# A change to a kernel

A Trainium2 kernel in Tile for eight cores. Each change is traced through the code before it is run; then its result is given, and at the end why.

## The inputs

From the reference program:

~~~python
kernel_name = 'mk_xattn_ffn_d1_seqx_r8_5ba744'
~~~

The reference program's inputs, by name, type and shape, before any split over the cores:

~~~text
x: bfloat16 [16, 256, 128]
ctx_768: bfloat16 [16, 1601, 96]
L0_xattn_Wq: bfloat16 [128, 1024]
L0_xattn_Wk: bfloat16 [96, 1024]
L0_xattn_Wv: bfloat16 [96, 1024]
L0_xattn_Wo: bfloat16 [1024, 128]
L0_xattn_bo: bfloat16 [128]
L0_ffn_router_weight: bfloat16 [32, 128]
L0_ffn_router_bias: bfloat16 [32]
L0_ffn_gate_w: bfloat16 [32, 64, 128]
L0_ffn_up_w: bfloat16 [32, 64, 128]
L0_ffn_down_w: bfloat16 [32, 128, 64]
L0_ffn_shared_gate_w: bfloat16 [128, 128]
L0_ffn_shared_up_w: bfloat16 [128, 128]
L0_ffn_shared_down_w: bfloat16 [128, 128]
~~~

## The kernel

This version passes the check below.

~~~python
from contextlib import ExitStack
from concourse import bass, mybir
from concourse.bass import MemoryType
from concourse.kernels.custom_comms.mesh import tile_mesh_allgather_device
F32 = mybir.dt.float32
F16 = mybir.dt.float16
BF16 = mybir.dt.bfloat16
ALU = mybir.AluOpType
ACTF = mybir.ActivationFunctionType
ENG = mybir.EngineType
PSUM = MemoryType.PSUM
NK = 1601
NT = 13
TAIL = NK - 12 * 128
def input_shard_spec():
    s = ("core_a", "core_b", "hbm")
    return {"x": (s, None, None), "ctx_768": (s, None, None)}
class Background:
    def __init__(self):
        self.step = 0
        self.queue = []
        self.pe = self.dve = 0
        self.forced = False
    def add(self, name, gen, due):
        at = next((k for k, i in enumerate(self.queue) if i[3] > due), len(self.queue))
        self.queue.insert(at, [name, gen, self.step, due])
    def run_one(self, item):
        try:
            pe, dve, wait = next(item[1])
            item[2] = self.step + wait
            self.pe -= pe
            self.dve -= dve
        except StopIteration:
            self.queue.remove(item)
    def fill(self, pe, dve):
        self.pe = min(self.pe + pe, pe)
        self.dve = min(self.dve + dve, dve)
        while self.pe > 0 and self.dve > 0:
            item = next((i for i in self.queue if i[2] <= self.step), None)
            if item is None:
                return
            self.run_one(item)
    def finish(self, name=None):
        while self.queue and (name is None or any(i[0] == name for i in self.queue)):
            self.forced = True
            self.run_one(self.queue[0])
            self.forced = False
def kernel(tc, ins, outs):
    nc = tc.nc
    out = outs[0]
    x_d, ctx_d = ins["x"], ins["ctx_768"]
    with ExitStack() as es:
        cp = es.enter_context(tc.tile_pool(name="const", bufs=1))
        wp = es.enter_context(tc.tile_pool(name="work", bufs=3))
        kp = es.enter_context(tc.tile_pool(name="kt", bufs=3))
        pp = es.enter_context(tc.tile_pool(name="pt", bufs=4))
        dp = es.enter_context(tc.tile_pool(name="dr", bufs=1, space=MemoryType.DRAM))
        ps_s = es.enter_context(tc.tile_pool(name="ps_s", bufs=3, space=PSUM))
        ps_a = es.enter_context(tc.tile_pool(name="ps_a", bufs=2, space=PSUM))
        ps_m = es.enter_context(tc.tile_pool(name="ps_m", bufs=3, space=PSUM))
        es.enter_context(tc.manual_schedule(engines={ENG.PE, ENG.Activation, ENG.DVE, ENG.Pool}))
        vcopy, acopy = nc.vector.tensor_copy, nc.scalar.copy
        def mm_tile(shape, dt=F32):
            return ps_m.tile(shape, dt, tag="mm", name="mm")
        x_sb = cp.tile([128, 4, 128], BF16, name="x_sb")
        ctx_sb = cp.tile([128, 2, NT, 96], BF16, name="ctx_sb")
        wq_sb = cp.tile([128, 1024], BF16, name="wq_sb")
        wk_sb = cp.tile([96, 1024], BF16, name="wk_sb")
        wv_sb = cp.tile([96, 1024], BF16, name="wv_sb")
        wo_sb = cp.tile([128, 8, 128], BF16, name="wo_sb")
        bo_sb = cp.tile([128, 128], BF16, name="bo_sb")
        rb_sb = cp.tile([128, 32], BF16, name="rb_sb")
        rw_sb = cp.tile([32, 128], BF16, name="rw_sb")
        g_sb = cp.tile([128, 17, 128], BF16, name="g_sb")
        u_sb = cp.tile([128, 17, 128], BF16, name="u_sb")
        d_sb = cp.tile([128, 17, 128], BF16, name="d_sb")
        ld = nc.sync.dma_start
        xv = x_d[:, :, :].rearrange("b (p j) h -> p b (j h)", p=128)
        xs = x_sb[:].rearrange("p (b j) h -> p b (j h)", b=2)
        cv = [ctx_d[b, 0:1536, :].rearrange("(p j) c -> p j c", p=128) for b in range(2)]
        ld(out=xs[:, 0, :], in_=xv[:, 0, :])
        ld(out=wq_sb[:, 0:512], in_=ins["L0_xattn_Wq"][:, 0:512])
        ld(out=wk_sb[:, 0:512], in_=ins["L0_xattn_Wk"][:, 0:512])
        ld(out=ctx_sb[:, 0, 0:6, :], in_=cv[0][:, 0:6, :])
        ld(out=wv_sb[:], in_=ins["L0_xattn_Wv"][:, :])
        ld(out=ctx_sb[:, 0, 6:12, :], in_=cv[0][:, 6:12, :])
        ld(out=ctx_sb[0:TAIL, 0, 12, :], in_=ctx_d[0, 1536:NK, :])
        ld(out=wq_sb[:, 512:1024], in_=ins["L0_xattn_Wq"][:, 512:1024])
        ld(out=wk_sb[:, 512:1024], in_=ins["L0_xattn_Wk"][:, 512:1024])
        ld(out=xs[:, 1, :], in_=xv[:, 1, :])
        ld(out=ctx_sb[:, 1, 0:12, :], in_=cv[1])
        ld(out=ctx_sb[0:TAIL, 1, 12, :], in_=ctx_d[1, 1536:NK, :])
        ld(out=rw_sb[:], in_=ins["L0_ffn_router_weight"][:, :])
        ld(out=bo_sb[:], in_=ins["L0_xattn_bo"][:].partition_broadcast(128))
        ld(out=rb_sb[:], in_=ins["L0_ffn_router_bias"][:].partition_broadcast(128))
        ld(out=wo_sb[:], in_=ins["L0_xattn_Wo"][:, :].rearrange("(c p) d -> p c d", p=128))
        ld(out=g_sb[:, 0:16, :], in_=ins["L0_ffn_gate_w"][:, :, :].rearrange("(c k) i h -> (k i) c h", k=2))
        ld(out=u_sb[:, 0:16, :], in_=ins["L0_ffn_up_w"][:, :, :].rearrange("(c k) i h -> (k i) c h", k=2))
        ld(out=d_sb[:, 0:16, :].rearrange("p c (k i) -> p (c k) i", k=2),
           in_=ins["L0_ffn_down_w"][:, :, :].rearrange("e h i -> h e i"))
        ld(out=g_sb[:, 16, :], in_=ins["L0_ffn_shared_gate_w"][:, :])
        ld(out=u_sb[:, 16, :], in_=ins["L0_ffn_shared_up_w"][:, :])
        ld(out=d_sb[:, 16, :], in_=ins["L0_ffn_shared_down_w"][:, :])
        idb = cp.tile([128, 128], BF16, name="idb")
        idh = cp.tile([128, 128], F16, name="idh")
        idf = cp.tile([128, 128], F32, name="idf")
        warm = cp.tile([128, 512], BF16, name="warm")
        nc.vector.memset(warm[:], 0.0)
        nc.gpsimd.memset(idf[:], 0.0)
        nc.gpsimd.affine_select(out=idf[:], in_=idf[:], compare_op=ALU.not_equal, fill=1.0, base=0,
                                pattern=[[-1, 128]], channel_multiplier=1)
        nhalf = cp.tile([128, 4], F32, name="nhalf")
        nc.gpsimd.memset(nhalf[:], -0.5)
        vcopy(out=idb[:], in_=idf[:])
        vcopy(out=idh[:], in_=idf[:])
        wt = mm_tile([128, 512])
        for _ in range(7):
            nc.tensor.matmul(wt[:], warm[:, 0:128], warm[:], start=True, stop=True)
        def ln_stats(src, mv, t):
            st = wp.tile([128, 6], F32, name="st", tag="st")
            nc.vector.bn_stats(out=st[:], in_=src)
            nc.vector.bn_aggr(out=mv[:, t, :], in_=st[:])
        def ln_rstd(mv, rs, t0, t1):
            nc.vector.tensor_scalar(out=rs[:, t0:t1], in0=mv[:, t0:t1, 1], scalar1=1e-5, scalar2=None, op0=ALU.add)
            nc.gpsimd.tensor_tensor(out=rs[:, t0:t1], in0=rs[:, t0:t1], in1=nhalf[:, t0:t1], op=ALU.pow)
        def ln_apply(dst, src, mv, rs, t):
            nc.vector.tensor_scalar(out=dst, in0=src, scalar1=mv[:, t, 0:1], scalar2=rs[:, t:t + 1],
                                    op0=ALU.subtract, op1=ALU.mult)
        xn = cp.tile([128, 4, 128], F16, name="xn")
        xnT = cp.tile([128, 512], F16, name="xnT")
        mva = cp.tile([128, 4, 2], F32, name="mva")
        rsa = cp.tile([128, 4], F32, name="rsa")
        def ln1_stats(b):
            for t in (2 * b, 2 * b + 1):
                ln_stats(x_sb[:, t, :], mva, t)
            ln_rstd(mva, rsa, 2 * b, 2 * b + 2)
        def ln1_apply(b):
            for t in (2 * b, 2 * b + 1):
                ln_apply(xn[:, t, :], x_sb[:, t, :], mva, rsa, t)
        def ln1_tr(b, eng):
            pt = mm_tile([128, 256], F16)
            for i in range(2):
                nc.tensor.transpose(pt[:, i * 128:(i + 1) * 128], xn[:, 2 * b + i, :], idh[:])
            eng(out=xnT[:, b * 256:(b + 1) * 256], in_=pt[:])
        ctxT = cp.tile([96, 2, NK], BF16, name="ctxT")
        def ctx_transpose(b, j0, j1, eng):
            pt = mm_tile([96, 1024], BF16)
            for j in range(j0, j1):
                n = 128 if j < 12 else TAIL
                nc.tensor.transpose(pt[:, (j - j0) * 128:(j - j0) * 128 + n], ctx_sb[0:n, b, j, :],
                                    idb[0:n, 0:n])
            n = min(NK, j1 * 128) - j0 * 128
            eng(out=ctxT[:, b, j0 * 128:j0 * 128 + n], in_=pt[:, 0:n])
        wqT = cp.tile([128, 8, 128], BF16, name="wqT")
        wkT = cp.tile([128, 8, 96], BF16, name="wkT")
        Am = cp.tile([128, 16, 96], F16, name="Am")
        QP = cp.tile([96, 2, 16, 256], F16, name="QP")
        def a_tr(p0, p1, e1, e2):
            n = p1 - p0
            t1 = mm_tile([128, 4, 128], BF16)
            for p in range(p0, p1):
                nc.tensor.transpose(t1[:, p - p0, :], wq_sb[:, p * 128:(p + 1) * 128], idb[:])
            e1(out=wqT[:, p0:p1, :], in_=t1[:, 0:n, :])
            t2 = mm_tile([128, 4, 96], BF16)
            for p in range(p0, p1):
                nc.tensor.transpose(t2[:, p - p0, :], wk_sb[:, p * 128:(p + 1) * 128], idb[0:96, 0:96])
            e2(out=wkT[:, p0:p1, :], in_=t2[:, 0:n, :])
        def a_mm(p0, p1, e1, e2):
            n = p1 - p0
            ms = [mm_tile([128, 4, 96]) for _ in range(2)]
            for p in range(p0, p1):
                for sd in range(2):
                    o = sd * 64
                    nc.tensor.matmul(ms[sd][:, p - p0, :], wqT[o:o + 64, p, :], wkT[o:o + 64, p, :],
                                     start=True, stop=True)
            av = Am[:].rearrange("c (p s) d -> c p s d", s=2)
            for sd, e in enumerate((e1, e2)):
                e(out=av[:, p0:p1, sd, :], in_=ms[sd][:, 0:n, :])
        def q_proj(b, p, eng=None):
            m = mm_tile([96, 2, 256])
            for i in range(2):
                nc.tensor.matmul(m[:, i, :], Am[:, 2 * p + i, :], xnT[:, b * 256:(b + 1) * 256], start=True, stop=True)
            (eng or vcopy)(out=QP[:, b, 2 * p:2 * p + 2, :], in_=m[:])
        VT = {}
        def v_alloc(b, p):
            if b == 0:
                VT[b, p] = kp.tile([128, NT, 2, 65], F16, name="vt", tag="vt")
            else:
                VT[b, p] = cp.tile([128, NT, 2, 65], F16, name="vt1_%d" % p)
            nc.gpsimd.memset(VT[b, p][:, :, :, 64:65], 1.0)
        def v_proj(b, p, c, eng=None):
            v = VT[b, p]
            j0, j1 = 4 * c, min(4 * c + 4, NT)
            n = 128 if c < 3 else TAIL
            m = mm_tile([128, 4, 2, 64])
            for j in range(j0, j1):
                nc.tensor.matmul(m[0:n, j - j0, :, :], ctxT[:, b, j * 128:j * 128 + n],
                                 wv_sb[:, p * 128:(p + 1) * 128], start=True, stop=True)
            (eng or vcopy)(out=v[0:n, j0:j1, :, 0:64], in_=m[0:n, 0:j1 - j0, :, :])
        ln1_stats(0)
        a_tr(0, 1, acopy, acopy)
        a_mm(0, 1, acopy, acopy)
        ln1_apply(0)
        ln1_tr(0, vcopy)
        ctx_transpose(0, 0, 4, acopy)
        q_proj(0, 0, vcopy)
        sel = cp.tile([32, 2048], F16, name="sel")
        tiny = cp.tile([128, 32], F32, name="tiny")
        gs_t = [cp.tile([128, 8], F32, name="gs%d" % t) for t in range(4)]
        def late_consts():
            nc.gpsimd.memset(sel[:], 1.0)
            nc.gpsimd.affine_select(out=sel[:], in_=sel[:], compare_op=ALU.is_ge, fill=0.0, base=0,
                                    pattern=[[1, 2048]], channel_multiplier=-64)
            nc.gpsimd.affine_select(out=sel[:], in_=sel[:], compare_op=ALU.is_ge, fill=0.0, base=63,
                                    pattern=[[-1, 2048]], channel_multiplier=64)
            nc.gpsimd.iota(tiny[:], pattern=[[-1, 32]], base=0, channel_multiplier=0,
                           allow_small_or_imprecise_dtypes=True)
            nc.gpsimd.tensor_scalar(out=tiny[:], in0=tiny[:], scalar1=1e-20, scalar2=0.0, op0=ALU.mult, op1=ALU.add)
            for t in range(4):
                nc.gpsimd.memset(gs_t[t][:], -3e38)
        gT = cp.tile([128, 17, 128], BF16, name="gT")
        uT = cp.tile([128, 17, 128], BF16, name="uT")
        dT = cp.tile([128, 17, 128], BF16, name="dT")
        rwT = cp.tile([128, 32], F32, name="rwT")
        xb = cp.tile([128, 4, 128], F32, name="xb")
        rbf = cp.tile([128, 32], F32, name="rbf")
        def w_tr(src, dst, c0, c1):
            pt = mm_tile([128, 4, 128], BF16)
            for c in range(c0, c1):
                nc.tensor.transpose(pt[:, c - c0, :], src[:, c, :], idb[:])
            vcopy(out=dst[:, c0:c1, :], in_=pt[:, 0:c1 - c0, :])
        def small_prep():
            pt = mm_tile([128, 32], BF16)
            nc.tensor.transpose(pt[:], rw_sb[:], idb[0:32, 0:32])
            vcopy(out=rwT[:], in_=pt[:])
            for t in range(4):
                nc.gpsimd.tensor_tensor(out=xb[:, t, :], in0=x_sb[:, t, :], in1=bo_sb[:], op=ALU.add)
            nc.gpsimd.tensor_copy(out=rbf[:], in_=rb_sb[:])
        bg = Background()
        def g_q(b, p, eng=None):
            q_proj(b, p, eng)
            yield 262, 598, 0
        def g_v(b, p):
            v_alloc(b, p)
            for c in range(4):
                v_proj(b, p, c)
                yield (264, 598, 0) if c < 3 else (66, 200, 0)
        def g_start():
            v_alloc(0, 0)
            v_proj(0, 0, 0)
            yield 264, 598, 0
            ctx_transpose(0, 4, 8, vcopy)
            yield 264, 600, 0
            v_proj(0, 0, 1)
            yield 264, 598, 0
            ctx_transpose(0, 8, 13, vcopy)
            yield 330, 700, 0
            v_proj(0, 0, 2)
            yield 264, 598, 0
            v_proj(0, 0, 3)
            yield 66, 200, 0
        def g_a(p0, p1):
            a_tr(p0, p1, vcopy, vcopy)
            yield 100 * (p1 - p0), 800, 1
            a_mm(p0, p1, vcopy, vcopy)
            yield 100 * (p1 - p0), 800, 0
        def g_b1():
            ln1_stats(1)
            yield 0, 700, 3
            ln1_apply(1)
            yield 0, 400, 1
            ln1_tr(1, vcopy)
            yield 131, 330, 0
            for j0, j1 in ((0, 4), (4, 8), (8, 12), (12, 13)):
                ctx_transpose(1, j0, j1, vcopy)
                yield 264, 598, 0
        def g_w():
            late_consts()
            small_prep()
            yield 66, 200, 0
            for s, d in ((g_sb, gT), (u_sb, uT), (d_sb, dT)):
                for c0 in range(0, 17, 4):
                    w_tr(s, d, c0, min(17, c0 + 4))
                    yield 264, 598, 0
        OT = [cp.tile([128, 8, 128], F16, name="oT%d" % t) for t in range(4)]
        RL = cp.tile([128, 64], F32, name="RL")
        fin_a = cp.tile([128, 3, 128], BF16, name="fin_a")
        fin_b = cp.tile([128, 128], BF16, name="fin_b")
        rl_used = [0]
        class Unit:
            def __init__(self, b, tiles, p):
                self.b, self.tiles, self.p = b, tiles, p
                self.nq = len(tiles)
                self.w = 128 * self.nq
                self.per = 2 // self.nq
                self.q0 = (tiles[0] % 2) * 128
                self.steps = [list(range(j, min(j + self.per, 12))) for j in range(0, 12, self.per)] + [[12]]
                self.acc = None
                self.sims, self.pts = {}, {}
            def rows(self, i):
                return 128 if self.steps[i][0] < 12 else TAIL
            def sim(self, i):
                if i == 0:
                    bg.finish("q%d_%d" % (self.b, self.p))
                s = ps_s.tile([128, self.per, 2, self.w], F32, name="s", tag="s")
                n = self.rows(i)
                for k, j in enumerate(self.steps[i]):
                    nc.tensor.matmul(s[0:n, k, :, :], ctxT[:, self.b, j * 128:j * 128 + n],
                                     QP[:, self.b, 2 * self.p:2 * self.p + 2, self.q0:self.q0 + self.w],
                                     start=True, stop=True)
                self.sims[i] = s
            def exp(self, i):
                n, nj = self.rows(i), len(self.steps[i])
                pt = pp.tile([128, self.per, 2, self.w], BF16, name="pt", tag="pt")
                nc.scalar.activation(out=pt[0:n, 0:nj, :, :], in_=self.sims.pop(i)[0:n, 0:nj, :, :], func=ACTF.Exp,
                                     scale=0.125)
                self.pts[i] = pt
            def av(self, i):
                if self.acc is None:
                    if (self.b, self.p) != (0, 0):
                        bg.finish("v%d_%d" % (self.b, self.p))
                    self.acc = ps_a.tile([128, 4, 128], F32, name="acc", tag="acc")
                n, pt = self.rows(i), self.pts.pop(i)
                for k, j in enumerate(self.steps[i]):
                    for h in range(2):
                        for t in range(self.nq):
                            nc.tensor.matmul(self.acc[:, h * self.nq + t, 0:65], pt[0:n, k, h, t * 128:t * 128 + 128],
                                             VT[self.b, self.p][0:n, j, h, :],
                                             start=(j == 0 and h == 0 and t == 0), stop=(j == 12),
                                             skip_group_check=True)
                if i == len(self.steps) - 1:
                    self.norm()
            def norm(self):
                nq, ns = self.nq, 2 * self.nq
                rl = RL[:, rl_used[0]:rl_used[0] + ns]
                rl_used[0] += ns
                nc.vector.reciprocal(out=rl, in_=self.acc[:, 0:ns, 64])
                on = wp.tile([128, 2, 2, 64], F16, name="on", tag="on")
                nc.vector.tensor_tensor(
                    out=on[:, 0:nq, :, :].rearrange("q t h d -> q h t d"),
                    in0=self.acc[:, 0:ns, 0:64].rearrange("q (h t) d -> q h t d", t=nq),
                    in1=rl.rearrange("q (h t) -> q h t", t=nq).unsqueeze(3).to_broadcast([128, 2, nq, 64]),
                    op=ALU.mult)
                def g():
                    yield 0, 100, 1
                    tp = mm_tile([128, nq, 128], F16)
                    for i in range(nq):
                        nc.tensor.transpose(tp[:, i, :], on[:, i, :, :], idh[:])
                    for i, t in enumerate(self.tiles):
                        vcopy(out=OT[t][:, self.p, :], in_=tp[:, i, :])
                    yield 66 * nq, 200 * nq, 0
                bg.add("fin%d_%d" % (self.tiles[0], self.p), g(), -1)
        def post_bufs(nt, key):
            n = nt * 128
            return dict(
                key=key, nt=nt, n=n, routed=0,
                x1=cp.tile([128, nt, 128], F32, name="x1" + key),
                xn2=cp.tile([128, nt, 128], F32, name="xn2" + key),
                xnTf=cp.tile([128, n], F32, name="xnTf" + key),
                xnTh=cp.tile([128, n], F16, name="xnTh" + key),
                wT=cp.tile([32, n], F16, name="wT" + key),
                hid=cp.tile([128, 17, n], F16, name="hid" + key),
                mv=cp.tile([128, 2, 2], F32, name="mv" + key),
                rs=cp.tile([128, 2], F32, name="rs" + key))
        def wo_mm(y, t, c):
            nc.tensor.matmul(y, OT[t][:, c, :], wo_sb[:, c, :], start=(c == 0), stop=(c == 7))
        def x1_stats(B, i, t, y):
            nc.vector.tensor_tensor(out=B["x1"][:, i, :], in0=y, in1=xb[:, t, :], op=ALU.add)
            ln_stats(B["x1"][:, i, :], B["mv"], i)
        def x1_transpose(B):
            tp = mm_tile([128, 512])
            for i in range(B["nt"]):
                nc.tensor.transpose(tp[:, i * 128:(i + 1) * 128], B["xn2"][:, i, :], idf[:])
            return tp[:, 0:B["n"]]
        def g_wo(B, tiles):
            for i, t in enumerate(tiles):
                y = mm_tile([128, 128])
                for c in range(4):
                    wo_mm(y[:], t, c)
                yield 264, 0, 0
                for c in range(4, 8):
                    wo_mm(y[:], t, c)
                x1_stats(B, i, t, y[:])
                yield 264, 500, 0
            nt = len(tiles)
            ln_rstd(B["mv"], B["rs"], 0, nt)
            yield 0, 100, 2
            for i in range(nt):
                ln_apply(B["xn2"][:, i, :], B["x1"][:, i, :], B["mv"], B["rs"], i)
            yield 0, 200 * nt, 1
            tp = x1_transpose(B)
            vcopy(out=B["xnTh"][:], in_=tp)
            vcopy(out=B["xnTf"][:], in_=tp)
            yield 132 * nt, 400 * nt, 1
        def router_logits(B):
            lg = mm_tile([128, B["nt"], 32])
            for i in range(B["nt"]):
                nc.tensor.matmul(lg[:, i, :], B["xnTf"][:, i * 128:(i + 1) * 128], rwT[:], start=True, stop=True)
            return lg
        def router_exp(B, lg):
            sc = wp.tile([128, B["nt"], 32], F32, name="sc", tag="sc")
            nc.scalar.activation(out=sc[:], in_=lg[:], func=ACTF.Exp, scale=-1.0)
            return sc
        def router_pick(B, sc, t, scale):
            nt = B["nt"]
            def tl(name, shape, dt=F32):
                return wp.tile([128] + shape, dt, name=name, tag=name)
            v = nc.vector
            v.tensor_scalar(out=sc[:], in0=sc[:], scalar1=1.0, scalar2=None, op0=ALU.add)
            yield
            v.reciprocal(out=sc[:], in_=sc[:])
            yield
            sf = tl("sf", [nt, 32])
            v.tensor_tensor(out=sf[:], in0=sc[:], in1=rbf[:].unsqueeze(1).to_broadcast([128, nt, 32]), op=ALU.add)
            yield
            m8 = tl("m8", [nt, 4, 8])
            for i in range(nt):
                for g in range(4):
                    v.max(out=m8[:, i, g, :], in_=sf[:, i, g * 8:(g + 1) * 8])
            yield
            g8 = tl("g8", [nt, 8])
            for i in range(nt):
                v.tensor_tensor(out=gs_t[t + i][:, 0:4], in0=m8[:, i, :, 0], in1=m8[:, i, :, 1], op=ALU.add)
            yield
            for i in range(nt):
                v.max(out=g8[:, i, :], in_=gs_t[t + i][:])
            yield
            tm = tl("tm", [nt, 32])
            for i in range(nt):
                v.scalar_tensor_tensor(out=tm[:, i, :].rearrange("p (g e) -> p g e", g=4),
                                       in0=gs_t[t + i][:, 0:4].unsqueeze(2).to_broadcast([128, 4, 8]),
                                       scalar=g8[:, i, 1:2],
                                       in1=sf[:, i, :].rearrange("p (g e) -> p g e", g=4),
                                       op0=ALU.is_ge, op1=ALU.mult)
            yield
            v.tensor_tensor(out=tm[:], in0=tm[:], in1=tiny[:].unsqueeze(1).to_broadcast([128, nt, 32]), op=ALU.add)
            yield
            t8 = tl("t8", [nt, 8])
            for i in range(nt):
                v.max(out=t8[:, i, :], in_=tm[:, i, :])
            yield
            ws = tl("wsel", [nt, 32])
            sm = tl("sm", [nt])
            for i in range(nt):
                v.scalar_tensor_tensor(out=ws[:, i, :], in0=tm[:, i, :], scalar=t8[:, i, 3:4], in1=sc[:, i, :],
                                       op0=ALU.is_ge, op1=ALU.mult, accum_out=sm[:, i:i + 1])
            yield
            v.tensor_scalar(out=sm[:], in0=sm[:], scalar1=1e-20, scalar2=None, op0=ALU.add)
            yield
            v.reciprocal(out=sm[:], in_=sm[:])
            yield
            wh = tl("wh", [nt, 32], F16)
            for i in range(nt):
                v.tensor_scalar(out=wh[:, i, :], in0=ws[:, i, :], scalar1=sm[:, i:i + 1], scalar2=scale, op0=ALU.mult,
                                op1=ALU.mult)
            B["wh"] = wh
        def router_T(B, tp, eng):
            for i in range(B["nt"]):
                nc.tensor.transpose(tp[:, i * 128:(i + 1) * 128], B["wh"][:, i, :], idh[:])
            eng(out=B["wT"][:], in_=tp)
        def g_router(B, t):
            lg = router_logits(B)
            yield 100, 0, 1
            sc = router_exp(B, lg)
            yield 0, 0, 1
            for _ in router_pick(B, sc, t, 1.25):
                yield 0, 150 * B["nt"], 1
            yield 0, 150, 1
            tp = mm_tile([32, 512], F16)
            router_T(B, tp[:, 0:B["n"]], vcopy)
            nc.sync.dma_start(out=B["wd"][:], in_=B["wT"][:])
            wv_ = B["wd"][:].rearrange("(c k) n -> k c n", k=2)
            for k in range(2):
                nc.sync.dma_start(out=B["wb"][k * 64:(k + 1) * 64, :, :], in_=wv_[k].partition_broadcast(64))
            B["routed"] = bg.step + 9
            yield 66 * B["nt"], 330, 0
        def chunk_gu(g, u, B, c):
            nc.tensor.matmul(g, gT[:, c, :], B["xnTh"][:], start=True, stop=True)
            nc.tensor.matmul(u, uT[:, c, :], B["xnTh"][:], start=True, stop=True)
        def g_chunk(B, cs):
            n, m = B["n"], len(cs)
            gu = mm_tile([128, 2, m, n])
            for i, c in enumerate(cs):
                chunk_gu(gu[:, 0, i, :], gu[:, 1, i, :], B, c)
            yield n * m, 0, 1
            th = wp.tile([128, m, n], F32, name="th", tag="th")
            nc.scalar.activation(out=th[:], in_=gu[:, 0], func=ACTF.Tanh, scale=0.5)
            t1 = wp.tile([128, m, n], F32, name="t1", tag="t1")
            nc.vector.scalar_tensor_tensor(out=t1[:], in0=th[:], scalar=1.0, in1=gu[:, 0], op0=ALU.add, op1=ALU.mult)
            yield 0, m * n + 80, 0
            h = B["hid"][:, cs[0]:cs[0] + m, :]
            if cs == [16]:
                nc.vector.scalar_tensor_tensor(out=h, in0=t1[:], scalar=0.5, in1=gu[:, 1], op0=ALU.mult, op1=ALU.mult)
            else:
                nc.vector.tensor_tensor(out=h, in0=t1[:], in1=gu[:, 1], op=ALU.mult)
            yield 0, m * n + 80, 0
        def g_hid(B):
            while not B["routed"] or (B["routed"] > bg.step and not bg.forced):
                yield 0, 0, 1
            for c in range(0, 16, 4):
                nc.vector.tensor_tensor(out=B["hid"][:, c:c + 4, :], in0=B["hid"][:, c:c + 4, :],
                                        in1=B["wb"][:, c:c + 4, :], op=ALU.mult)
                yield 0, 2 * B["n"] + 66, 0
        def g_down(B, i, t):
            y = mm_tile([128, 128])
            for c in range(17):
                nc.tensor.matmul(y[:], B["hid"][:, c, i * 128:(i + 1) * 128], dT[:, c, :],
                                 start=(c == 0), stop=(c == 16))
                if c % 6 == 5:
                    yield 400, 0, 0
            nc.vector.tensor_tensor(out=fin_a[:, t, :], in0=y[:], in1=B["x1"][:, i, :], op=ALU.add)
            yield 330, 200, 0
        def add_post(tiles, key, due):
            B = post_bufs(len(tiles), key)
            B["wd"] = dp.tile([32, B["n"]], F16, name="wd" + key)
            B["wb"] = cp.tile([128, 16, B["n"]], F16, name="wb" + key)
            def g():
                yield from g_wo(B, tiles)
                bg.add("rt" + key, g_router(B, tiles[0]), -1)
                m = 256 // B["n"]
                yield from g_chunk(B, [16])
                for c in range(0, 16, m):
                    yield from g_chunk(B, list(range(c, c + m)))
                yield from g_hid(B)
                for i, t in enumerate(tiles):
                    yield from g_down(B, i, t)
                if key == "b1a":
                    gather_a()
            bg.add("post" + key, g(), due)
        def pe_warm(n):
            w = ps_a.tile([128, 512], F32, name="acc", tag="acc")
            for _ in range(n):
                nc.tensor.matmul(w[:], warm[:, 0:128], warm[:], start=True, stop=True)
        def tail_ffn(y, t):
            B = post_bufs(1, "t")
            x1_stats(B, 0, t, y)
            ln_rstd(B["mv"], B["rs"], 0, 1)
            ln_apply(B["xn2"][:, 0, :], B["x1"][:, 0, :], B["mv"], B["rs"], 0)
            pe_warm(6)
            tp = x1_transpose(B)
            acopy(out=B["xnTf"][:], in_=tp)
            vcopy(out=B["xnTh"][:], in_=tp)
            lg = router_logits(B)
            sc = router_exp(B, lg)
            pick = router_pick(B, sc, t, 2.5)
            G, W = {}, {}
            def gu(k):
                cs = [16] if k == 4 else list(range(4 * k, 4 * k + 4))
                m = len(cs)
                g = ps_s.tile([128, 4, 128], F32, name="s", tag="s")
                u = g[:, 1:2, :] if k == 4 else ps_m.tile([128, 4, 128], F32, name="mm", tag="mm")[:]
                for i, c in enumerate(cs):
                    nc.tensor.matmul(g[:, i, :], gT[:, c, :], B["xnTh"][:], start=True, stop=True)
                sg = wp.tile([128, 4, 128], F16, name="sg", tag="sg")
                for i, c in enumerate(cs):
                    nc.tensor.matmul(u[:, i, :], uT[:, c, :], B["xnTh"][:], start=True, stop=True)
                nc.scalar.activation(out=sg[:, 0:m, :], in_=g[:, 0:m, :], func=ACTF.Silu)
                G[k] = (cs, sg, u)
            def t2(k):
                cs, sg, u = G[k]
                m = len(cs)
                nc.vector.tensor_tensor(out=B["hid"][:, cs[0]:cs[0] + m, :], in0=sg[:, 0:m, :], in1=u, op=ALU.mult)
            def wb(k):
                w = ps_a.tile([128, 4, 128], F32, name="acc", tag="acc")
                for i in range(4):
                    c = 4 * k + i
                    nc.tensor.matmul(w[:, i, :], sel[:, c * 128:(c + 1) * 128], B["wT"][:], start=True, stop=True)
                W[k] = wp.tile([128, 4, 128], F16, name="wbt", tag="wbt", bufs=4)
                acopy(out=W[k][:], in_=w[:])
            def hid(k):
                h = B["hid"][:, 4 * k:4 * k + 4, :]
                nc.vector.tensor_tensor(out=h, in0=h, in1=W[k][:], op=ALU.mult)
            gu(4)
            gu(0)
            gu(1)
            pe_warm(3)
            for _ in range(8):
                next(pick)
            t2(4)
            next(pick)
            t2(0)
            next(pick)
            t2(1)
            for _ in pick:
                pass
            gu(2)
            tp = ps_a.tile([32, 512], F16, name="acc", tag="acc")
            router_T(B, tp[:, 0:128], vcopy)
            t2(2)
            yd = ps_s.tile([128, 128], F32, name="s", tag="s")
            def down(k):
                for c in G[k][0]:
                    nc.tensor.matmul(yd[:], B["hid"][:, c, :], dT[:, c, :], start=(c == 16), stop=(c == 15))
            wb(0)
            wb(1)
            gu(3)
            down(4)
            hid(0)
            wb(2)
            hid(1)
            t2(3)
            wb(3)
            down(0)
            hid(2)
            down(1)
            hid(3)
            down(2)
            down(3)
            nc.vector.tensor_tensor(out=fin_b[:], in0=yd[:], in1=B["x1"][:, 0, :], op=ALU.add)
        every_a = cp.tile([128, 8, 384], BF16, name="every_a")
        every_b = cp.tile([128, 8, 128], BF16, name="every_b")
        ov = out[:, :, :].rearrange("(r b) (p j) h -> b j p r h", r=8, p=128, j=2)
        groups = [list(range(8))]
        def gather_a():
            tile_mesh_allgather_device(tc, every_a[:], fin_a[:].rearrange("p t h -> p (t h)"),
                                       "R p f -> S p R f", replica_groups=groups)
            nc.sync.dma_start(out=out[:, :, :].rearrange("(r b) (p j) h -> b p r (j h)", r=8, p=128)[0],
                              in_=every_a[:, :, 0:256])
            nc.sync.dma_start(out=ov[1, 0], in_=every_a[:, :, 256:384])
        def gather_b():
            tile_mesh_allgather_device(tc, every_b[:], fin_b[:], "R p f -> S p R f", replica_groups=groups)
            nc.sync.dma_start(out=ov[1, 1], in_=every_b[:])
        units = [Unit(0, [0, 1], p) for p in range(8)] + [Unit(1, [2], p) for p in range(8)] + \
                [Unit(1, [3], p) for p in range(8)]
        flat = [(u, i) for u in units for i in range(len(u.steps))]
        flat[0][0].sim(0)
        flat[1][0].sim(1)
        bg.add("start", g_start(), 1)
        bg.add("a1", g_a(1, 4), 8)
        bg.add("a2", g_a(4, 8), 40)
        for p in range(1, 8):
            bg.add("q0_%d" % p, g_q(0, p), 13 * p - 3)
            bg.add("v0_%d" % p, g_v(0, p), 13 * p - 1)
        bg.add("b1", g_b1(), 70)
        bg.add("w", g_w(), 90)
        for p in range(8):
            bg.add("q1_%d" % p, g_q(1, p), 102 + 7 * p - 3)
            bg.add("v1_%d" % p, g_v(1, p), 104 + 7 * p - 1)
        prev = None
        for s, (u, i) in enumerate(flat):
            bg.step = s
            ui = units.index(u)
            if ui == 8 and i == 2:
                bg.finish("fin0_7")
                add_post([0, 1], "b0", 160)
            if ui == 16 and i == 2:
                bg.finish("fin2_7")
                add_post([2], "b1a", 210)
            u.exp(i)
            if s + 2 < len(flat):
                flat[s + 2][0].sim(flat[s + 2][1])
            if prev:
                prev[0].av(prev[1])
            bg.fill(*((205, 450) if u.b == 0 else (205, 520)))
            prev = (u, i)
        yw = mm_tile([128, 128])
        bg.finish("fin3_6")
        for c in range(7):
            wo_mm(yw[:], 3, c)
        prev[0].av(prev[1])
        bg.finish()
        wo_mm(yw[:], 3, 7)
        tail_ffn(yw[:], 3)
        gather_b()
~~~

## The check

Each version is built for the chip and then run in the instruction-level simulator with its race detector on. The run must end, and the outputs must be finite and agree with the reference within bounds. A version can fail by a data race, a semaphore race, a deadlock, NaN or inf, wrong values, a read of memory that it has not written, or a refusal by the build. The simulator fills memory that was never written with NaN and refuses most reads of bytes that still belong to an earlier tile. Tile gives a tile its slot at its first write; tiles of one tag take their slots in the order in which the code first writes them, while other ready work may be reordered; a deadlock over slots is found when the kernel is built.

## Change 1, to the kernel above

~~~diff
--- before.py
+++ after.py
@@ -12,6 +12,7 @@
 NK = 1601
 NT = 13
 TAIL = NK - 12 * 128
+NV = 11
 def input_shard_spec():
     s = ("core_a", "core_b", "hbm")
     return {"x": (s, None, None), "ctx_768": (s, None, None)}
@@ -21,6 +22,7 @@
         self.queue = []
         self.pe = self.dve = 0
         self.forced = False
+        self.done = 0
     def add(self, name, gen, due):
         at = next((k for k, i in enumerate(self.queue) if i[3] > due), len(self.queue))
         self.queue.insert(at, [name, gen, self.step, due])
@@ -52,7 +54,7 @@
     with ExitStack() as es:
         cp = es.enter_context(tc.tile_pool(name="const", bufs=1))
         wp = es.enter_context(tc.tile_pool(name="work", bufs=3))
-        kp = es.enter_context(tc.tile_pool(name="kt", bufs=3))
+        kp = es.enter_context(tc.tile_pool(name="kt", bufs=NV))
         pp = es.enter_context(tc.tile_pool(name="pt", bufs=4))
         dp = es.enter_context(tc.tile_pool(name="dr", bufs=1, space=MemoryType.DRAM))
         ps_s = es.enter_context(tc.tile_pool(name="ps_s", bufs=3, space=PSUM))
@@ -183,10 +185,7 @@
             (eng or vcopy)(out=QP[:, b, 2 * p:2 * p + 2, :], in_=m[:])
         VT = {}
         def v_alloc(b, p):
-            if b == 0:
-                VT[b, p] = kp.tile([128, NT, 2, 65], F16, name="vt", tag="vt")
-            else:
-                VT[b, p] = cp.tile([128, NT, 2, 65], F16, name="vt1_%d" % p)
+            VT[b, p] = kp.tile([128, NT, 2, 65], F16, name="vt", tag="vt")
             nc.gpsimd.memset(VT[b, p][:, :, :, 64:65], 1.0)
         def v_proj(b, p, c, eng=None):
             v = VT[b, p]
@@ -241,6 +240,8 @@
             q_proj(b, p, eng)
             yield 262, 598, 0
         def g_v(b, p):
+            while bg.done < 8 * b + p - NV + 1:
+                yield 0, 0, 1
             v_alloc(b, p)
             for c in range(4):
                 v_proj(b, p, c)
@@ -331,6 +332,7 @@
                 if i == len(self.steps) - 1:
                     self.norm()
             def norm(self):
+                bg.done += 1
                 nq, ns = self.nq, 2 * self.nq
                 rl = RL[:, rl_used[0]:rl_used[0] + ns]
                 rl_used[0] += ns
@@ -342,7 +344,7 @@
                     in1=rl.rearrange("q (h t) -> q h t", t=nq).unsqueeze(3).to_broadcast([128, 2, nq, 64]),
                     op=ALU.mult)
                 def g():
-                    yield 0, 100, 1
+                    yield 0, 100, 3
                     tp = mm_tile([128, nq, 128], F16)
                     for i in range(nq):
                         nc.tensor.transpose(tp[:, i, :], on[:, i, :, :], idh[:])
@@ -384,14 +386,14 @@
                 yield 264, 500, 0
             nt = len(tiles)
             ln_rstd(B["mv"], B["rs"], 0, nt)
-            yield 0, 100, 2
+            yield 0, 100, 3
             for i in range(nt):
                 ln_apply(B["xn2"][:, i, :], B["x1"][:, i, :], B["mv"], B["rs"], i)
-            yield 0, 200 * nt, 1
+            yield 0, 200 * nt, 2
             tp = x1_transpose(B)
             vcopy(out=B["xnTh"][:], in_=tp)
             vcopy(out=B["xnTf"][:], in_=tp)
-            yield 132 * nt, 400 * nt, 1
+            yield 132 * nt, 400 * nt, 2
         def router_logits(B):
             lg = mm_tile([128, B["nt"], 32])
             for i in range(B["nt"]):
@@ -465,7 +467,7 @@
             yield 0, 0, 1
             for _ in router_pick(B, sc, t, 1.25):
                 yield 0, 150 * B["nt"], 1
-            yield 0, 150, 1
+            yield 0, 150, 2
             tp = mm_tile([32, 512], F16)
             router_T(B, tp[:, 0:B["n"]], vcopy)
             nc.sync.dma_start(out=B["wd"][:], in_=B["wT"][:])
@@ -651,7 +653,7 @@
                 flat[s + 2][0].sim(flat[s + 2][1])
             if prev:
                 prev[0].av(prev[1])
-            bg.fill(*((205, 450) if u.b == 0 else (205, 520)))
+            bg.fill(*((215, 480) if u.b == 0 else (250, 600)))
             prev = (u, i)
         yw = mm_tile([128, 128])
         bg.finish("fin3_6")
~~~

### Trace

1. Hunks in order.
- `NV = 11` is a new module constant.
- `self.done = 0` is a new counter on `Background`.
- Pool `kt` goes from 3 to `NV` slots.
- `v_alloc` takes every `VT[b, p]` from tag `vt`. The eight permanent `vt1_%d` tiles go.
- `g_v` gains a gate, `while bg.done < 8 * b + p - NV + 1`, yielding `0, 0, 1`.
- `norm` gains `bg.done += 1`.
- The waits of `fin`, `g_wo` (three) and `g_router` (one) grow by one or two steps.
- The fill budgets become (215, 480) and (250, 600).

No engine instruction is added. Emission order and the homes of the V tiles change.

2. Space. A `vt` tile is 13·2·65·2 = 3380 bytes per partition. Before, 3 ring slots plus 8 permanent tiles made 11; now there are 11 ring slots. SBUF does not grow, and PSUM pools are untouched.

3. Ring lifetime. Are eleven slots enough when batch 1 tiles are read twice? The units are eight of batch 0, then eight with tiles `[2]`, then eight with `[3]`, the last two groups both reading `VT[1, p]`. Number the allocations k = 8b + p, 0 to 15. Allocations 0 to 10 need no release. Number 11 (b=1, p=3) needs the slot of number 0; number 15 needs that of number 4. All five displaced tiles are batch 0 tiles, read by one unit only. At the end tiles 5 to 7 and 8 to 15 are resident, exactly 11. No batch 1 tile is ever displaced before its second reading.

4. Does the gate match those slots? It opens at `done` ≥ k − 10: k=10 at 0, k=11 at 1, k=15 at 5. `bg.done += 1` sits in `norm`, called after the last matmul of `av` has been emitted, and units end in order 0, 1, 2. So when `v_alloc` for k=11 emits its Pool `memset`, every reader of allocation 0 is already earlier in the PE stream. The wait for the slot's release therefore points backward only, and no cycle can close through it. Tile generates that wait; the Python counter only fixes emission order.

5. Can the gate spin for ever inside `finish`, where `done` cannot change? `finish` always runs `queue[0]` until the name leaves. A gated item must stand at the front with `done` too low. `v1_3` has due 124. Items behind it are first demanded by `sim` of unit (1,4) at step 130, or by `finish("v1_3")` from `av` of unit (1,3) near step 126. Batch 0 ends at flat index 103 and its last `norm` falls at step 104, so `done` is at least 8 by then and the largest demand is 5. `finish("fin0_7")` at step 106 concerns items of due −1, which stand in front. In `fill`, a gated item is set to `step + 1`, so the selection moves on and does not loop.

6. Allocation order. Could `v1_4` overtake `v1_3`? `done` changes only in `av`, before `fill`, so both see one value in a step, and `v1_4` needs more. The other yields of `g_v` have wait 0, so a started item stays first. First writes of `vt` follow k.

7. Contents of a recycled slot. The `memset` fills column 64 for all 128 partitions, and `v_proj` writes columns 0 to 63 for `0:n` rows. `av` reads `[0:n, j, h, :]` with n = 65 at j = 12. Every byte read was written under the new tile.

8. Do larger budgets let a consumer run before its producer is emitted? `a_tr` charges 800 of DVE against at most 480, so the step ends and `a_mm` is ready at the next, ahead of `q0_4`. `g_b1` first charges 700, also ending its step. It then waits 3, and later 1 after `ln1_apply`. Standing between it and `q1_0` are `q0_6`, `v0_6`, `q0_7`, `v0_7`, about 5184 of DVE, and `w` with about 9170. About four steps at 480 give about 1920. `q1_0` cannot be reached before `ln1_tr(1)` and the context transposes.

9. The longer `fin` wait. `OT[t]` must be complete before `wo_mm`. `finish("fin0_7")` and `finish("fin2_7")` precede the `add_post` calls, and items of due −1 are in insertion order, so earlier fins have gone. For tile 3, `finish("fin3_6")` precedes c = 0 to 6, and the full `bg.finish()` precedes c = 7. The `on` tag has 3 slots and one tile per unit of at least 7 steps; a 3-step delay leaves room.

10. PSUM tag `mm`, three slots, tiles held across yields: can new timing hold all three while a fourth is asked for? Holders are `g_wo`'s y, `g_chunk`'s gu, `g_down`'s y and `g_router`'s lg. A chunk of `b0` or a pair of `b1a` charges PE 256. That exceeds 250, so `pe` ends below zero and nothing else starts in that step; next step the ready item is first again. Work in batch 1 puts `b0`'s chunks around steps 135 to 172, and its router is emitted well before its chunks end. So `b1a`, added at step 162, normally meets `b0` only, giving at most two holders plus a transient.

11. The end, with `yw` live. A pending chunk holds gu, `yw` the second, and perhaps lg the third. In `bg.finish()` the router at due −1 runs first: it emits the Exp that frees lg, then asks for `tp`. `fin3_7` was added later and follows it. A slot is free each time, on backward waits only. `g_hid` cannot spin, since `forced` lifts the step test and `routed` is set by the router ahead of it.

12. Longer `g_wo` and `g_router` waits. `tp` is allocated after its wait and copied before its yield, so nothing extra is held. `wh` lives in `wp` with 3 slots and only two background routers. `gather_a` is emitted at the end of `b1a`. `post b0` is ahead of it in the queue, and the only long stall of `b0` then, `g_hid`, is far shorter than the work of `b1a`. Under `finish`, `b0` goes first. So `fin_a` for tiles 0 and 1 precedes the gather.

13. Engines. The opcodes, operands and dtypes of every emitted instruction are those printed before; Pool still touches only SBUF. The Trainium skill's warning that consecutive Pool instructions are no barrier between cores is not newly engaged: the `memset` reads nothing.

14. Weighing. The riskiest new access is the Pool `memset` and DVE copy into the slot of `VT[0, 0]` for `v1_3`. It is closed by `while bg.done < 8 * b + p - NV + 1` together with the increment in `norm` after the last `av` matmul. What is left is a slot deadlock on `mm` from shifted timing, which the 256 charge makes unlikely. The forecast is a pass.

Verdict before the run: it passes the check (chance of passing: 88 in 100).

### Result

The version passed the check.

## Why change 1 passed

A near version deadlocked:

~~~text
concourse.bass_interp.DeadlockException: Deadlock detected!
Tile vt_1038 (needed by I-1039, InstMemset from kernel.py::190) is waiting for a slot of tag 'vt' (without tag= or offset=, a tile's tag is its name) of pool 'kt' (bufs=3); all of that tag's slots are held by vt_696, vt_763, vt_958.
Tile mm_1090 (needed by I-1091, InstMatmult from kernel.py::197) is waiting for a slot of tag 'mm' (without tag= or offset=, a tile's tag is its name) of pool 'ps_m' (bufs=3); all of that tag's slots are held by mm_1040, mm_1054, mm_1068.
If the tiles on a line above must be live at the same time, raise bufs= for their tag or give some of them another tag.
[cut]
~~~

From that version to this one:

~~~diff
--- before.py
+++ after.py
@@ -13,4 +13,5 @@
 NT = 13
 TAIL = NK - 12 * 128
+NV = 11
 def input_shard_spec():
     s = ("core_a", "core_b", "hbm")
@@ -22,4 +23,5 @@
         self.pe = self.dve = 0
         self.forced = False
+        self.done = 0
     def add(self, name, gen, due):
         at = next((k for k, i in enumerate(self.queue) if i[3] > due), len(self.queue))
@@ -53,5 +55,5 @@
         cp = es.enter_context(tc.tile_pool(name="const", bufs=1))
         wp = es.enter_context(tc.tile_pool(name="work", bufs=3))
-        kp = es.enter_context(tc.tile_pool(name="kt", bufs=3))
+        kp = es.enter_context(tc.tile_pool(name="kt", bufs=NV))
         pp = es.enter_context(tc.tile_pool(name="pt", bufs=4))
         dp = es.enter_context(tc.tile_pool(name="dr", bufs=1, space=MemoryType.DRAM))
@@ -184,8 +186,5 @@
         VT = {}
         def v_alloc(b, p):
-            if b == 0:
-                VT[b, p] = kp.tile([128, NT, 2, 65], F16, name="vt", tag="vt")
-            else:
-                VT[b, p] = cp.tile([128, NT, 2, 65], F16, name="vt1_%d" % p)
+            VT[b, p] = kp.tile([128, NT, 2, 65], F16, name="vt", tag="vt")
             nc.gpsimd.memset(VT[b, p][:, :, :, 64:65], 1.0)
         def v_proj(b, p, c, eng=None):
@@ -242,4 +241,6 @@
             yield 262, 598, 0
         def g_v(b, p):
+            while bg.done < 8 * b + p - NV + 1:
+                yield 0, 0, 1
             v_alloc(b, p)
             for c in range(4):
@@ -332,4 +333,5 @@
                     self.norm()
             def norm(self):
+                bg.done += 1
                 nq, ns = self.nq, 2 * self.nq
                 rl = RL[:, rl_used[0]:rl_used[0] + ns]
~~~

The weakest place is the V ring. Without the gate, `v_alloc` writes a `vt` tile as soon as the background queue reaches it, while the slot it needs is freed only after `av` matmuls that may be emitted later on the in-order PE stream.

The near version already has the enlarged fill budgets and longer waits, but keeps `bufs=3` and no gate; only batch 0 uses the tag there. Its message shows a fourth tile, `vt_1038`, whose memset waits while `vt_696`, `vt_763` and `vt_958` hold the slots. `mm_1040`, `mm_1054` and `mm_1068` are likely its V products, whose copies write the same tile and so wait for the same slot; the matmul needing `mm_1090` then waits on PE, likely ahead of the `av` matmuls that would free a `vt` slot. The starting kernel, which also has three slots and no gate, passes; it differs from the near version only in its smaller budgets, 205 and 450 for batch 0, and its shorter waits, so these kept V work from running that far ahead.

Here `NV = 11`, so allocations 0 to 10 need no release. From the twelfth, `while bg.done < 8 * b + p - NV + 1` lets the memset be emitted only once `norm` has counted the displaced batch 0 unit, whose last reader is then already emitted. Batch 1 tiles, read twice, are never displaced. The deciding rule is the message's: a tile waits until its tag has a free slot. It is a build-time refusal, so nothing reaches a chip.

The trace in hindsight. Step 3 decided it, by the right cause: eleven slots, which remove the wait that the message prints. The gate of step 4 asks that each later release wait point backward, but here the queue reaches `v1_3` only after those readers are emitted; no run shown tests the slots without the gate. The counts of steps 2, 3 and 4 hold: 3380 bytes, `done` at least k − 10, only allocations 11 to 15 displacing 0 to 4.

Step 10 is false in "next step the ready item is first again": `rt` items are added with due −1 and stand ahead of the chunk, whose post item has due 160 or 210. Step 6's "a started item stays first" is false in the same way, since `fin` items of due −1 go ahead of a started `g_v`; they write no `vt` tile, so the order of first writes stands. Its "steps 135 to 172" and "at most two holders", step 11's "A slot is free each time" and step 12's "far shorter" were estimates, not counts. The pass settles that this emission order builds without a slot deadlock and that the gathered values agree; it does not confirm those step numbers.

To carry over. When scheduling budgets let a background producer run further ahead, count how many tiles of its tag are written before the readers of the displaced tile are emitted, and check that an emission gate counts those readers.
